# A change to a kernel

A Trainium2 kernel in Tile. Each change is traced through the code before it is run; then its result is given, and at the end why.

## The inputs

From the reference program:

~~~python
kernel_name = 'mk_adj_resnorm_d2_adj_64_948a06'
~~~

The reference program's inputs, by name, type and shape:

~~~text
x: float32 [128, 128, 64]
adj: float32 [128, 128, 128]
L0_gnn_W1: float32 [128, 192]
L0_gnn_b1: float32 [192]
L0_gnn_W2: float32 [192, 64]
L0_gnn_b2: float32 [64]
L1_gnn_W1: float32 [64, 64]
L1_gnn_b1: float32 [64]
L1_gnn_W2: float32 [64, 64]
L1_gnn_b2: float32 [64]
L1_gnn_W_ih: float32 [192, 64]
L1_gnn_b_ih: float32 [192]
L1_gnn_W_hh: float32 [192, 64]
L1_gnn_b_hh: float32 [192]
~~~

## The kernel

This version passes the check below.

~~~python
from contextlib import ExitStack
import concourse.bass as bass
import concourse.tile as tile
from concourse import mybir
from concourse.masks import make_identity, make_upper_triangular
from concourse._compat import with_exitstack
F32 = mybir.dt.float32
BF16 = mybir.dt.bfloat16
I32 = mybir.dt.int32
AF = mybir.ActivationFunctionType
ALU = mybir.AluOpType
AX = mybir.AxisListType
N = 128
F = 64
H = 192
HC = 96
G = 4
K = 64
W0 = 8
W1 = 4
C = 2
CH = 2
BIGR = 2.0 ** 23
EPS = 1e-5
PER = 100000
TIMETABLE = {
    "load": (-268618,), "masks": (-266066,), "ranks": (-232900, -232900), "degrees": (-257102, -254423),
    "turned": (-224742, -220574), "counts": (-234901,), "offsets": (-217678, -211964, -197704, -192380, -189932),
    "owners": (-35894, -35894), "places": (-179586, -177714),
    "pieces": (-221915, -212465, -212465, -212025, -212025, -210034, -207896, -206287, -204509, -201502, -201502),
    "others": (-93885, -63613), "values0": (-168677, -168312, -168312), "pick0": (-187243, -177588, -157318, -147219),
    "pick1": (-101562, -99096), "over0": (-86465, -86465), "over2": (-91716, -89070), "base0": (-71690,),
    "base1": (-115079,), "base2": (-74898,), "base3": (-66289,), "together0": (-90368, -86071, -54801),
    "sums0": (-16639, -16639, -6895), "joined0": (-42043,), "joined2": (-9054,),
    "together1": (-31159, -22707, -22707), "together2": (-54332, -29252, -26680), "sums2": (-10324, -7550, -6743),
    "together3": (-14410, -11697, -11388), "second": (1322, 1729, 6614, 12070, 12714, 14947), "turn": (17589, 19125),
    "message1": (22148, 22871), "message2": (24221, 25357), "message3": (34134, 47496),
    "gates": (52002, 52335, 59212, 59212, 60471, 61641),
    "update": (63484, 134926, 134926, 146356, 147450, 212137, 231447, 236648, 276814),
    "seed0": (-137838, -111380, -107532, -90909, -89996, -88760, -70167, -48540),
    "gather0": (-132826, -123102, -109699, -102053, -101463, -95122, -90696, -82750, -82750, -77811, -77618, -69952,
        -66122, -48012, -38905, -32104), "keep0": (-129922, -97944, -81962, -65602),
    "reduce": (-116740, -102949, -100299, -89511, -89215, -81357, -75312, -71801, -69013, -44762, -33692, -24596),
    "seed1": (-80653, -43141), "gather1": (-77673, -72671, -67801, -55447, -41338, -33923, -28108, -20295),
    "keep1": (-76545, -38998), "reduce1": (-70927, -59829, -52180, -31003, -23063, -16037),
}
SETUP = (-227883, -212853, -185033, -155144, -101231, 22249)
FIRST = {
    "load": (-236749, -176840), "masks": (-192323,), "ranks": (-160512, -153527), "degrees": (-172354, -159518),
    "turned": (-108605, -102394), "counts": (-146837,), "offsets": (-115482, -109556, -106790, -103472, -99536),
    "places": (-98687, -93949),
    "pieces": (-169807, -166786, -164278, -164278, -164278, -164278, -158634, -152826, -143767, -142875, -113691),
    "values0": (-148521, -139633, -130220), "pick0": (-141784, -133982, -133982, -103074), "pick1": (-92485, -74065),
    "over0": (-88306, -87641),
}
@with_exitstack
def adj_resnorm_kernel(
    ctx: ExitStack,
    tc: tile.TileContext,
    x: bass.AP,
    xT: bass.AP,
    adjT: bass.AP,
    w1: bass.AP,
    b1: bass.AP,
    w2: bass.AP,
    b2: bass.AP,
    g_w1: bass.AP,
    g_b1: bass.AP,
    g_w2: bass.AP,
    g_b2: bass.AP,
    w_ihT: bass.AP,
    b_ih: bass.AP,
    w_hhT: bass.AP,
    b_hh: bass.AP,
    out: bass.AP,
):
    nc = tc.nc
    NB = x.shape[1]
    ng = NB // G
    const = ctx.enter_context(tc.tile_pool(name="const", bufs=1))
    ident = const.tile([N, N], F32, name="ident")
    ident_h = const.tile([N, N], BF16, name="ident_h")
    minus = const.tile([N, N], BF16, name="minus")
    upper = const.tile([N, N], F32, name="upper")
    incl = const.tile([N, N], BF16, name="incl")
    incl2 = const.tile([N, N], BF16, name="incl2")
    strict = const.tile([N, N], BF16, name="strict")
    strict_w = const.tile([N, N], BF16, name="strict_w")
    halves = const.tile([N, 2], BF16, name="halves")
    ones_h = const.tile([N, N], BF16, name="ones_h")
    zeros = const.tile([N, 512], BF16, name="zeros")
    nhalf = const.tile([N, G], F32, name="nhalf")
    nseg_all = const.tile([N, NB], BF16, name="nseg_all")
    iota = const.tile([N, N], BF16, name="iota")
    step = const.tile([N, N], BF16, name="step")
    ramp = const.tile([N, W0 + W1, N], BF16, name="ramp")
    wab = const.tile([N, 2, H], F32, name="wab")
    wall = const.tile([N, 2 * H], F32, name="wall")
    w2c = const.tile([N, 2, F], F32, name="w2c")
    b1c = const.tile([N, 2], F32, name="b1c")
    b2bc = const.tile([N, F], F32, name="b2bc")
    NBI = H + 256 + F
    bias = const.tile([N, NBI], F32, name="bias")
    three = const.tile([N, NBI], BF16, name="three")
    bi = const.tile([N, H], F32, name="bi")
    b1r, bias3, gb2 = three[:, 0:H], three[:, H : H + 256], three[:, H + 256 : NBI]
    gw1 = const.tile([N, N], F32, name="gw1")
    gw2 = const.tile([N, N], F32, name="gw2")
    gb1 = const.tile([N, 1], F32, name="gb1")
    wm = const.tile([N, H], F32, name="wm")
    wx = const.tile([N, H], F32, name="wx")
    def each(t, n):
        return t.rearrange("p (o c) -> p o c", o=1).to_broadcast([t.shape[0], n, t.shape[1]])
    def three_rows(cs, piece, at):
        for c in range(3):
            nc.vector.tensor_copy(piece[:, cs], bias[:, cs])
            if c == 0:
                nc.vector.tensor_scalar(three[:, cs], piece[:, cs], at[:, c : c + 1], None, ALU.mult)
            else:
                nc.vector.scalar_tensor_tensor(
                    out=three[:, cs], in0=piece[:, cs], scalar=at[:, c : c + 1], in1=three[:, cs],
                    op0=ALU.mult, op1=ALU.add,
                )
            if c < 2:
                nc.vector.tensor_sub(bias[:, cs], bias[:, cs], piece[:, cs])
    def setup(ps_g, ps_w):
        def spread(t, src):
            nc.sync.dma_start(t, src.rearrange("(o n) -> o n", o=1).to_broadcast(list(t.shape)))
        for h in range(2):
            nc.sync.dma_start(wab[h * F : (h + 1) * F], w1.rearrange("(c f) h -> f c h", c=2))
        yield
        nc.vector.memset(bias, 0.0)
        nc.sync.dma_start(w2c[:, 0, :], w2[0:N])
        for h in range(2):
            nc.sync.dma_start(w2c[h * F : (h + 1) * F, 1, :], w2[N:H])
        spread(bias[0:3, 0:H], b1)
        spread(bias[F : F + 3, 0 : H - N], b1[N:H])
        spread(bias[F : F + 3, H - N : H], b1[0:N])
        nc.sync.dma_start(b1c[:, 0:1], b1[0:N].rearrange("(h o) -> h o", o=1))
        nc.sync.dma_start(b1c[0:F, 1:2], b1[N:H].rearrange("(h o) -> h o", o=1))
        make_identity(nc, ident)
        make_upper_triangular(nc, upper)
        nc.gpsimd.memset(nhalf, -0.5)
        for i in range(W0 + W1):
            nc.gpsimd.memset(ramp[:, i, :], 2.0 * i + 1.0)
        nc.vector.memset(ones_h, 1.0)
        nc.vector.memset(zeros, 0.0)
        nc.vector.memset(halves, 0.0)
        for h in range(2):
            nc.vector.memset(halves[h * K : (h + 1) * K, h : h + 1], 1.0)
        nc.vector.tensor_copy(ident_h, ident)
        nc.vector.tensor_scalar_mul(minus, ident, -1.0)
        nc.vector.tensor_sub(strict, upper, ident)
        nc.vector.scalar_tensor_tensor(out=incl2, in0=strict, scalar=2.0, in1=ident_h, op0=ALU.mult, op1=ALU.add)
        nc.vector.memset(incl2[0:K, K:N], 0.0)
        nc.vector.tensor_scalar_mul(strict_w, strict, -2.0 * W1)
        nc.vector.tensor_copy(incl, upper)
        nc.vector.tensor_copy(step, ident)
        nc.vector.tensor_sub(step[:, 1:N], ident[:, 1:N], ident[:, 0 : N - 1])
        at = const.tile([N, 3], F32, name="at")
        nc.vector.tensor_add(at, ident[:, 0:3], ident[:, F : F + 3])
        nc.vector.memset(gw1, 0.0)
        nc.vector.memset(gw2, 0.0)
        for i in range(3):
            p = ps_g.tile([N, 2, 512], F32, tag="g", name="pv")
            for c in range(2):
                nc.tensor.matmul(p[:, c, :], ones_h, zeros, start=True, stop=True)
        ips = ps_w.tile([N, N], F32, tag="w", name="ips")
        nc.tensor.matmul(ips, ones_h, strict, start=True, stop=True)
        yield
        nc.vector.tensor_add(wall[0:F, 0:H], wab[0:F, 0, :], wab[0:F, 1, :])
        nc.vector.tensor_scalar_mul(wall[0:F, H : 2 * H], wab[0:F, 1, :], -1.0)
        for o, c in ((0, slice(N, H)), (H - N, slice(0, N))):
            k = c.stop - c.start
            nc.vector.tensor_add(wall[F:N, o : o + k], wab[F:N, 0, c], wab[F:N, 1, c])
            nc.vector.tensor_scalar_mul(wall[F:N, H + o : H + o + k], wab[F:N, 1, c], -1.0)
        nc.vector.tensor_copy(iota, ips)
        yield
        piece = const.tile([N, NBI], BF16, name="piece")
        three_rows(slice(0, H), piece, at)
        yield
        for t, src in ((gw1, g_w1), (gw2, g_w2)):
            for h in range(2):
                nc.sync.dma_start(t[h * F : (h + 1) * F, h * F : (h + 1) * F], src)
        spread(bi, b_ih)
        spread(bias[:, H + F : H + 256], b_hh)
        spread(bias[:, H + 256 : NBI], g_b2)
        spread(b2bc, b2)
        for h in range(2):
            hs = slice(h * F, (h + 1) * F)
            nc.sync.dma_start(gb1[hs], g_b1.rearrange("(h o) -> h o", o=1))
            nc.sync.dma_start(wm[hs, 0:F], w_ihT[:, 128:H])
            nc.sync.dma_start(wm[hs, F:H], w_ihT[:, 0:128])
            nc.sync.dma_start(wx[hs, :], w_hhT)
        yield
        nc.vector.tensor_copy(bias[:, H : H + F], bi[:, 128:H])
        nc.vector.tensor_add(bias[:, H + F : 2 * H], bias[:, H + F : 2 * H], bi[:, 0:128])
        nc.vector.tensor_scalar_mul(bias[:, H + 256 : NBI], bias[:, H + 256 : NBI], 0.5)
        three_rows(slice(H, NBI), piece, at)
    def wide(t, n, w=F):
        return t.rearrange("p (g o) -> p g o", o=1).to_broadcast([N, n, w])
    def made(s, key, pool, shape, dtype, **how):
        if key not in s:
            s[key] = pool.tile(shape, dtype, **how)
        return s[key]
    def tail_parts(s, work, ps_w, n, store):
        name = s["name"]
        side = nc.vector if name == str(ng - 1) else nc.gpsimd
        def layernorm(y, tag, into):
            stats = work.tile([N, n, 6], F32, tag="st" + tag, name=f"stats{tag}_{name}")
            mv = work.tile([N, n, 2], F32, tag="mv" + tag, name=f"mv{tag}_{name}")
            for i in range(n):
                nc.vector.bn_stats(stats[:, i, :], y[:, i, :])
            for i in range(n):
                nc.vector.bn_aggr(mv[:, i, :], stats[:, i, :])
            yield
            ve = work.tile([N, n], F32, tag="ve" + tag, name=f"ve{tag}_{name}")
            nc.gpsimd.tensor_scalar(ve, mv[:, :, 1], EPS, None, ALU.add)
            nm = work.tile([N, n], F32, tag="nm" + tag, name=f"nm{tag}_{name}")
            nc.gpsimd.tensor_scalar(nm, mv[:, :, 0], -1.0, None, ALU.mult)
            rs = work.tile([N, n], F32, tag="rs" + tag, name=f"rs{tag}_{name}")
            nc.gpsimd.tensor_tensor(rs, ve, nhalf[:, 0:n], ALU.pow)
            yield
            nc.gpsimd.tensor_tensor(nm, nm, rs, ALU.mult)
            yield
            s[into] = work.tile([N, n, F], F32, tag=into, name=f"{into}_{name}")
            for i in range(n):
                nc.scalar.activation(
                    s[into][:, i, :], y[:, i, :], AF.Identity, bias=nm[:, i : i + 1], scale=rs[:, i : i + 1]
                )
        def filler(n):
            if name == str(ng - 1):
                p = s["spare"]
                for i in range(n):
                    nc.tensor.matmul(p, ones_h, zeros, start=True, stop=True)
        def second():
            ps = [ps_w.tile([N, 2, F], F32, tag="w", name=f"pw{name}") for h in range(2)]
            hm = s["hmT"]
            for i in range(n):
                nc.tensor.matmul(ps[i % 2][:, i // 2, :], hm[:, i // 2, i % 2, :], w2c[:, 0, :], start=i < 2, stop=False)
            yield
            for i in range(n):
                hs = slice(i % 2 * F, (i % 2 + 1) * F)
                nc.tensor.matmul(ps[i % 2][:, i // 2, :], hm[hs, i // 2, 2, :], w2c[hs, 1, :], start=False, stop=i >= 2)
            yield
            y = work.tile([N, n, F], F32, tag="y0", name=f"y0_{name}")
            for h in range(2):
                nc.vector.tensor_add(y[:, h:n:2, :], ps[h], s["t4"][:, h:n:2, :])
            filler(9)
            yield from layernorm(y, "0", "x1")
        def turn():
            p = ps_w.tile([N, 2, N], F32, tag="w", name=f"pt{name}")
            for i in range(2):
                nc.tensor.transpose(p[:, i, :], s["x1"][:, 2 * i : 2 * i + 2, :], ident)
            yield
            filler(2)
            s["x1T"] = work.tile([N, 2, N], F32, tag="x1T", name=f"x1T{name}")
            nc.scalar.copy(s["x1T"], p)
        def message1():
            p = ps_w.tile([N, 2, N], F32, tag="w", name=f"pm{name}")
            nc.tensor.matmul(p, gw1, s["x1T"], start=True, stop=True)
            yield
            filler(2)
            s["m1"] = work.tile([N, 2, N], F32, tag="m1", name=f"m1_{name}")
            nc.scalar.activation(s["m1"], p, AF.Relu, bias=gb1)
        def message2():
            p = ps_w.tile([N, n, F], F32, tag="w", name=f"pn{name}")
            nc.tensor.matmul(p, ones_h, each(gb2, n), start=True, stop=False)
            for i in range(2):
                nc.tensor.matmul(p[:, 2 * i : 2 * i + 2, :], s["m1"][:, i, :], gw2, start=False, stop=i == 1)
            yield
            filler(1)
            s["m2"] = work.tile([N, n, F], F32, tag="m2", name=f"m2_{name}")
            nc.scalar.activation(s["m2"], p, AF.Relu)
        def message3():
            p = ps_w.tile([N, 2, N], F32, tag="w", name=f"pa{name}")
            for i in range(2):
                for h in range(2):
                    nc.tensor.matmul(
                        p[h * F : (h + 1) * F, i, :], s["m2"][:, 2 * i + h, :], s["adjT"][:, 2 * i + h, :],
                        start=True, stop=True,
                    )
            yield
            filler(1)
            s["mT"] = work.tile([N, 2, N], F32, tag="mT", name=f"mT{name}")
            nc.scalar.activation(s["mT"], p, AF.Relu)
        def gates():
            ps = [ps_w.tile([N, 2, 256], F32, tag="w", name=f"pg{name}") for h in range(2)]
            hs = [slice(h * F, (h + 1) * F) for h in range(2)]
            for h in range(2):
                nc.tensor.matmul(ps[h], ones_h[hs[h]], each(bias3[hs[h]], 2), start=True, stop=False)
            for i in range(2):
                for h in range(2):
                    nc.tensor.matmul(ps[h][:, i, F:256], s["x1T"][hs[h], i, :], wx[hs[h]], start=False, stop=False)
                for h in range(2):
                    nc.tensor.matmul(ps[h][:, i, 0:H], s["mT"][hs[h], i, :], wm[hs[h]], start=False, stop=i == 1)
                yield
            s["rz"] = work.tile([N, n, 128], F32, tag="rz", name=f"rz{name}")
            s["n"] = work.tile([N, n, F], F32, tag="n", name=f"n_{name}")
            t = work.tile([N, n, F], F32, tag="rh", name=f"rh{name}")
            for h in range(2):
                gs = slice(h, n, 2)
                nc.scalar.activation(s["rz"][:, gs], ps[h][:, :, F:H], AF.Sigmoid)
                yield
                nc.vector.tensor_mul(t[:, gs], s["rz"][:, gs, 0:F], ps[h][:, :, H:256])
                nc.vector.tensor_add(s["n"][:, gs], ps[h][:, :, 0:F], t[:, gs])
                yield
        def update():
            t = work.tile([N, n, F], F32, tag="tn", name=f"tn{name}")
            nc.scalar.activation(t, s["n"], AF.Tanh)
            yield
            a = work.tile([N, n, F], F32, tag="ua", name=f"ua{name}")
            side.tensor_tensor(a, s["x1"], t, ALU.subtract)
            yield
            b = work.tile([N, n, F], F32, tag="ub", name=f"ub{name}")
            side.tensor_tensor(b, a, s["rz"][:, :, F:128], ALU.mult)
            yield
            c = work.tile([N, n, F], F32, tag="uc", name=f"uc{name}")
            side.tensor_tensor(c, b, t, ALU.add)
            yield
            y = work.tile([N, n, F], F32, tag="y1", name=f"y1_{name}")
            side.tensor_tensor(y, c, s["x1"], ALU.add)
            yield
            yield from layernorm(y, "1", "o")
            store(s["o"])
        parts = {"second": second, "turn": turn, "message1": message1, "message2": message2, "message3": message3}
        parts["gates"] = gates
        parts["update"] = update
        return parts
    with ExitStack() as fast:
        loads = fast.enter_context(tc.tile_pool(name="loads", bufs=4))
        prep = fast.enter_context(tc.tile_pool(name="prep", bufs=2))
        main = fast.enter_context(tc.tile_pool(name="main", bufs=4))
        work = fast.enter_context(tc.tile_pool(name="work", bufs=2))
        ps_g = fast.enter_context(tc.tile_pool(name="ps_g", bufs=3, space=bass.MemoryType.PSUM))
        ps_w = fast.enter_context(tc.tile_pool(name="ps_w", bufs=2, space=bass.MemoryType.PSUM))
        def loading(s):
            def part():
                g = s["g"]
                gs = slice(g * G, (g + 1) * G)
                s["adjT"] = loads.tile([N, G, N], F32, tag="adjT", name=f"adjT{g}")
                nc.sync.dma_start(s["adjT"], adjT[:, gs, :])
                if g == 0:
                    yield
                s["xT"] = loads.tile([N, 2, N], F32, tag="xT", name=f"xT{g}")
                for h in range(2):
                    nc.sync.dma_start(s["xT"][h * F : (h + 1) * F], xT[:, g * G + h : (g + 1) * G : 2, :])
                s["x"] = loads.tile([N, G, F], F32, tag="x", name=f"x{g}")
                nc.sync.dma_start(s["x"], x[:, gs, :])
                yield
            return part
        def prep_parts(s):
            g = s["g"]
            def masks():
                s["maskT"] = prep.tile([N, G, N], BF16, tag="maskT", name=f"maskT{g}", bufs=3)
                nc.gpsimd.tensor_scalar(s["maskT"], s["adjT"], 0.0, None, ALU.is_gt)
                yield
            def ranks():
                p = ps_w.tile([N, G, N], F32, tag="w", name=f"pc{g}")
                nc.tensor.matmul(p, incl2, s["maskT"], start=True, stop=True)
                yield
                s["rankT"] = prep.tile([N, G, N], BF16, tag="rankT", name=f"rankT{g}")
                nc.scalar.copy(s["rankT"], p)
            def degrees():
                p = ps_w.tile([N, G, 2], F32, tag="w", name=f"pd{g}")
                for i in range(G):
                    nc.tensor.matmul(p[:, i, :], s["maskT"][:, i, :], halves, start=True, stop=True)
                yield
                s["deg"] = prep.tile([N, G], F32, tag="deg", name=f"deg{g}", bufs=3)
                nc.vector.tensor_reduce(s["deg"], p, AX.X, ALU.add)
                s["larger"] = prep.tile([N, G], F32, tag="larger", name=f"larger{g}")
                nc.vector.tensor_reduce(s["larger"], p, AX.X, ALU.max)
            def counts():
                up = prep.tile([N, G], F32, tag="up", name=f"up{g}")
                less = (W1 - 1) / (2.0 * W1)
                nc.gpsimd.tensor_scalar(up, s["larger"], 1.0 / W1, less - float(W0) / W1, ALU.mult, ALU.add)
                rnd = prep.tile([N, G], F32, tag="rnd", name=f"rnd{g}")
                nc.gpsimd.tensor_scalar(rnd, up, less, BIGR, ALU.max, ALU.add)
                s["nseg"] = nseg_all[:, g * G : (g + 1) * G]
                nc.gpsimd.tensor_scalar(s["nseg"], rnd, BIGR, None, ALU.subtract)
                tot = prep.tile([N, G], F32, tag="tot", name=f"tot{g}")
                nc.gpsimd.tensor_scalar(tot, s["nseg"], 2.0 * W1, 2.0 * W0, ALU.mult, ALU.add)
                s["npad"] = prep.tile([N, G], F32, tag="npad", name=f"npad{g}")
                nc.gpsimd.tensor_tensor(s["npad"], tot, s["deg"], ALU.subtract)
                yield
            def offsets():
                p = ps_w.tile([N, 2, G], F32, tag="w", name=f"po{g}")
                for c, m in enumerate((strict, incl)):
                    nc.tensor.matmul(p[:, c, :], m, s["nseg"], start=True, stop=True)
                yield
                off = prep.tile([N, G], F32, tag="off", name=f"off{g}")
                nc.scalar.copy(off, p[:, 1, :])
                s["woff"] = prep.tile([N, G], BF16, tag="woff", name=f"woff{g}")
                nc.scalar.mul(s["woff"], p[:, 0, :], 2.0 * W1)
                yield
                s["till"] = prep.tile([N, G, N], BF16, tag="till", name=f"till{g}")
                for i in range(G):
                    nc.gpsimd.tensor_scalar(s["till"][:, i, :], iota, off[:, i : i + 1], None, ALU.is_lt)
                yield
                p = s["po"] = ps_w.tile([N, G, N], F32, tag="w", name=f"pp{g}")
                nc.tensor.matmul(p, step, s["till"], start=True, stop=True)
                yield
                s["own"] = prep.tile([N, G, N], BF16, tag="own", name=f"own{g}")
                nc.scalar.copy(s["own"], s["po"])
                s["own32"] = prep.tile([N, G, N], F32, tag="own32", name=f"own32_{g}")
                nc.scalar.copy(s["own32"], s["po"])
            def others():
                s["t4"] = prep.tile([N, G, F], F32, tag="t4", name=f"t4_{g}", bufs=3)
                nc.gpsimd.tensor_tensor(s["t4"], each(b2bc, G), wide(s["deg"], G), ALU.mult)
                yield
                nc.gpsimd.tensor_tensor(s["t4"], s["t4"], s["x"], ALU.add)
            def turned():
                p = ps_w.tile([N, G, N], BF16, tag="w", name=f"pr{g}")
                for i in range(G):
                    nc.tensor.transpose(p[:, i, :], s["rankT"][:, i, :], ident_h)
                yield
                s["rank"] = prep.tile([N, G, N], BF16, tag="rank", name=f"rank{g}")
                nc.scalar.copy(s["rank"], p)
            def owners():
                p = ps_w.tile([N, G, N], BF16, tag="w", name=f"pq{g}")
                for i in range(G):
                    nc.tensor.transpose(p[:, i, :], s["own"][:, i, :], ident_h)
                yield
                s["ownT"] = prep.tile([N, G, N], F32, tag="ownT", name=f"ownT{g}")
                nc.scalar.copy(s["ownT"], p)
            def places():
                p = ps_w.tile([N, G, N], F32, tag="w", name=f"ps{g}")
                nc.tensor.matmul(
                    p, ones_h, strict_w.rearrange("p (o n) -> p o n", o=1).to_broadcast([N, G, N]), start=True, stop=False
                )
                for i in range(G):
                    nc.tensor.matmul(
                        p[:, i, :], s["woff"][:, i : i + 1].to_broadcast([N, N]), s["own"][:, i, :], start=False, stop=False
                    )
                    nc.tensor.matmul(p[:, i, :], s["rank"][:, i, :], s["own"][:, i, :], start=False, stop=i == G - 1)
                yield
                s["place"] = prep.tile([N, G, N], BF16, tag="place", name=f"place{g}")
                nc.scalar.copy(s["place"], p)
            def equal(name, rows, src, first):
                n = rows.stop - rows.start
                nc.vector.tensor_tensor(
                    s[name][:, rows],
                    s[src].rearrange("p (o g) n -> p o g n", o=1).to_broadcast([N, n, G, N]),
                    ramp[:, first : first + n].rearrange("p (n o) r -> p n o r", o=1).to_broadcast([N, n, G, N]),
                    ALU.is_equal,
                )
            def pick0():
                s["pick0"] = prep.tile([N, W0, G, N], BF16, tag="pick0", name=f"pick0_{g}")
                for a in range(0, W0, 2 * C):
                    equal("pick0", slice(a, a + 2 * C), "rankT", a)
                    yield
                v = s["pick0"].rearrange("p (q h c) g n -> p q h c g n", q=2, h=2)
                for q in range(2):
                    nc.vector.tensor_tensor(v[:, q, 1], v[:, q, 1], v[:, q, 0], ALU.subtract)
                    yield
            def pick1():
                s["pick1"] = prep.tile([N, 2 * W1 - 1, G, N], BF16, tag="pick1", name=f"pick1_{g}")
                equal("pick1", slice(0, W1), "place", W0)
                yield
                p = s["pick1"]
                nc.vector.tensor_tensor(p[:, W1:], p[:, 1:W1], p[:, 0 : W1 - 1], ALU.subtract)
                yield
            def projected(ps, cols):
                for i in range(2):
                    for h in range(2):
                        ks = slice(h * F, (h + 1) * F)
                        nc.tensor.matmul(
                            ps[h][:, i, :], s["xT"][ks, i, :], wall[ks, cols], start=i == 0, stop=False,
                            skip_group_check=True,
                        )
            def values():
                ps = [ps_w.tile([N, 2, H], F32, tag="w", name=f"pu{g}") for h in range(2)]
                projected(ps, slice(0, H))
                for h in range(2):
                    ks = slice(h * F, (h + 1) * F)
                    nc.tensor.matmul(ps[h], ones_h[ks], each(b1r[ks], 2), start=False, stop=True, skip_group_check=True)
                yield
                for h in range(2):
                    u = made(s, "u", prep, [N, G, H], F32, tag="u", name=f"u{g}")
                    nc.scalar.copy(u[:, h::2, :], ps[h])
                    yield
            def pieces():
                p = ps_g.tile([N, 2, 512], F32, tag="g", name="pv")
                ps = [view(p)[:, h] for h in range(2)]
                projected(ps, slice(H, 2 * H))
                yield
                b = [prep.tile([N, G, H], BF16, tag=f"b{c}", name=f"b{c}_{g}") for c in range(3)]
                s["b0"], s["b1"], s["b2"] = b
                for c in range(3):
                    for h in range(2):
                        nc.scalar.copy(b[c][:, h::2, :], ps[h])
                        yield
                    for h in range(2 if c < 2 else 0):
                        nc.tensor.matmul(
                            ps[h], minus, b[c][:, h::2, :], start=False, stop=c == 1, skip_group_check=True
                        )
                        yield
            return {
                "masks": masks, "ranks": ranks, "degrees": degrees, "counts": counts, "offsets": offsets,
                "turned": turned, "owners": owners, "places": places, "pieces": pieces, "others": others,
                "pick0": pick0, "pick1": pick1, "values0": values,
            }
        nu = (W0 // C, W1)
        order = [(i, k) for i in range(G) for k in range(nu[0])], [(q, k) for q in range(G // 2) for k in range(nu[1])]
        def view(p):
            return p[:, :, 0 : C * H].rearrange("p c (b h) -> p c b h", b=C)
        def seeds(s, t):
            def part():
                for i, k in order[t]:
                    if k % (CH, W1)[t]:
                        continue
                    p = s["pv", t, i, k // CH if t == 0 else 0] = ps_g.tile([N, 2, 512], F32, tag="g", name="pv")
                    v = view(p)
                    if t:
                        src = s["us", i].rearrange("p (c b) h -> p c b h", c=1)
                    else:
                        src = s["u"][:, i, :].rearrange("p (c b h) -> p c b h", c=1, b=1)
                    nc.scalar.copy(v, src.to_broadcast(list(v.shape)))
                    yield
            return part
        def over(s, i0):
            def part():
                g = s["g"]
                p = ps_w.tile([N, 2, H], F32, tag="w", name=f"pz{g}")
                for i in range(2):
                    nc.tensor.matmul(
                        p[:, i, :], s["own32"][:, i0 + i, :], s["u"][:, i0 + i, :], start=True, stop=True
                    )
                yield
                us = main.tile([N, 2, H], F32, tag="us", name=f"us{g}")
                s["us", i0 // 2] = us
                nc.scalar.copy(us, p)
            return part
        def gathers(s, t):
            def part():
                for i, k in order[t]:
                    v = view(s["pv", t, i, k // CH if t == 0 else 0])
                    for j in range(C):
                        pick, gr = (s["pick1"][:, k and W1 - 1 + k, 2 * i + j, :], 2 * i + j) if t else (s["pick0"][:, C * k + j, i, :], i)
                        for c in range(3):
                            for h in range(2):
                                ks = slice(h * K, (h + 1) * K)
                                nc.tensor.matmul(
                                    v[:, h, j, :], pick[ks], s[f"b{c}"][ks, gr, :],
                                    start=False, stop=c == 2, skip_group_check=True,
                                )
                    yield
            return part
        def kept(s, t, i):
            if t:
                return s["acc1", i]
            return s["acc0", i // 2][:, i % 2]
        def keeps(s, t):
            def part():
                for i in range((G, G // 2)[t]):
                    if t:
                        s["acc1", i] = main.tile([N, 2, C, H], F32, tag="acc1", name=f"acc1_{s['g']}")
                    else:
                        made(s, ("acc0", i // 2), main, [N, 2, 2, C, H], F32, tag="acc0", name=f"acc0_{s['g']}")
                    nc.scalar.activation(kept(s, t, i), view(s["pv", t, i, 0]), AF.Relu)
                    yield
            return part
        def adds(s, t):
            def part():
                for i, k in order[t]:
                    if k:
                        a = kept(s, t, i)
                        nc.vector.scalar_tensor_tensor(
                            out=a, in0=view(s["pv", t, i, k // CH if t == 0 else 0]), scalar=0.0, in1=a,
                            op0=ALU.max, op1=ALU.add,
                        )
                        yield
            return part
        def base(s, i):
            def part():
                nb = s["nb", i] = main.tile([N, H], F32, tag="nb", name=f"nb{s['g']}")
                nc.scalar.activation(nb, s["u"][:, i, :], AF.Relu, scale=s["npad"][:, i : i + 1])
                yield
            return part
        def together(s, i):
            def part():
                f = kept(s, 0, i)
                nc.gpsimd.tensor_tensor(f[:, 0], f[:, 0], f[:, 1], ALU.add)
                yield
                nc.gpsimd.tensor_tensor(f[:, 0, 0], f[:, 0, 0], f[:, 0, 1], ALU.add)
                yield
                fs = made(s, ("fs", i // 2), main, [N, 2, H], F32, tag="fs", name=f"fs{s['g']}")
                nc.gpsimd.tensor_tensor(fs[:, i % 2], f[:, 0, 0], s["nb", i], ALU.subtract)
                yield
            return part
        def joined(s, q):
            def part():
                f = kept(s, 1, q)
                nc.gpsimd.tensor_tensor(f[:, 0], f[:, 0], f[:, 1], ALU.add)
                yield
            return part
        def sums(s, i0):
            def part():
                g, q = s["g"], i0 // 2
                p = ps_w.tile([N, 3, N], F32, tag="w", name=f"ph{g}")
                fs = s["fs", q].rearrange("p b h -> p (b h)")
                for i, c in ((0, 0), (1, 2), (2, 1)):
                    nc.tensor.matmul(
                        p[:, i, :], fs[:, c * N : (c + 1) * N], ident, start=i == 0, stop=False, is_transpose=True,
                        skip_group_check=True,
                    )
                yield
                a = kept(s, 1, q)
                for i in range(2):
                    nc.tensor.matmul(
                        p[:, i, :], a[:, 0, i, i * F : i * F + N], s["ownT"][:, i0 + i, :], start=False, stop=True,
                        skip_group_check=True,
                    )
                for i in range(2):
                    nc.tensor.matmul(
                        p[i * F : (i + 1) * F, 2, :], a[:, 0, i, (1 - i) * N : (1 - i) * N + F], s["ownT"][:, i0 + i, :],
                        start=False, stop=True, skip_group_check=True,
                    )
                yield
                hmT = made(s, "hmT", main, [N, 2, 3, N], F32, tag="hmT", name=f"hmT{g}", bufs=2)
                nc.scalar.copy(hmT[:, q], p)
            return part
        def spare(s):
            def part():
                s["spare"] = ps_g.tile([N, 2, 512], F32, tag="g", name="spare")[:, 0, :]
                yield
            return part
        states = [{"g": g, "name": str(g)} for g in range(ng)]
        def storer(g):
            return lambda o: nc.sync.dma_start(out[:, g * G : (g + 1) * G, :], o)
        plan = {}
        name, g, run = "setup", -1, setup(ps_g, ps_w)
        for t in SETUP:
            plan.setdefault(t, []).append(run)
        for g in range(ng):
            s = states[g]
            parts = {"load": loading(s), **prep_parts(s), **tail_parts(s, work, ps_w, G, storer(g))}
            for t in range(2):
                parts.update({f"seed{t}": seeds(s, t), f"gather{t}": gathers(s, t), f"keep{t}": keeps(s, t)})
                parts["reduce" if t == 0 else "reduce1"] = adds(s, t)
            if g == ng - 1:
                parts["spare"] = spare(s)
            for i in range(G):
                parts.update({f"base{i}": base(s, i), f"together{i}": together(s, i)})
            for i in (0, 2):
                parts.update({f"over{i}": over(s, i), f"sums{i}": sums(s, i), f"joined{i}": joined(s, i // 2)})
            if g == ng - 1:
                plan.setdefault(g * PER + TIMETABLE["reduce"][-1] + 1, []).append(parts["spare"]())
            for name, times in TIMETABLE.items():
                if g == 0 and name in FIRST:
                    times = FIRST[name] + times[len(FIRST[name]) :]
                run = parts[name]()
                for t in times:
                    plan.setdefault(g * PER + t, []).append(run)
        with tc.manual_schedule():
            for t in sorted(plan):
                for run in plan[t]:
                    next(run, None)
    with ExitStack() as slow:
        one = slow.enter_context(tc.tile_pool(name="one", bufs=1))
        ps_o = slow.enter_context(tc.tile_pool(name="ps_o", bufs=1, space=bass.MemoryType.PSUM))
        ps_t = slow.enter_context(tc.tile_pool(name="ps_t", bufs=2, space=bass.MemoryType.PSUM))
        pt = ps_o.tile([1, NB], F32, name="pt")
        nc.tensor.matmul(pt, ones_h[:, 0:1], nseg_all, start=True, stop=True)
        most = one.tile([1, 1], F32, name="most")
        nc.vector.tensor_reduce(most, pt, AX.X, ALU.max)
        most_i = one.tile([1, 1], I32, name="most_i")
        nc.vector.tensor_copy(most_i, most)
        flag = nc.values_load(most_i, min_val=0, max_val=N * N)
        with tc.If(flag > N):
            with tc.For_i(0, NB, 1) as b:
                bs = bass.ds(b, 1)
                s = {"name": "d", "adjT": one.tile([N, G, N], F32, name="d_adjT")}
                hmT = s["hmT"] = one.tile([N, 2, 3, N], F32, name="d_hmT")
                s["t4"] = one.tile([N, G, F], F32, name="d_t4")
                for t in (s["adjT"], hmT, s["t4"]):
                    nc.vector.memset(t, 0.0)
                nc.sync.dma_start(s["adjT"][:, 0:1], adjT[:, bs, :])
                s["x"] = one.tile([N, 1, F], F32, name="d_x")
                nc.sync.dma_start(s["x"], x[:, bs, :])
                dxT = one.tile([F, 1, N], F32, name="d_xT")
                nc.sync.dma_start(dxT, xT[:, bs, :])
                maskT = one.tile([N, N], BF16, name="d_maskT")
                nc.vector.tensor_scalar(maskT, s["adjT"][:, 0, :], 0.0, None, ALU.is_gt)
                pm = ps_o.tile([N, N], BF16, tag="m", name="d_pm")
                nc.tensor.transpose(pm, maskT, ident_h)
                mask = one.tile([N, N], BF16, name="d_mask")
                nc.vector.tensor_copy(mask, pm)
                deg = one.tile([N, 1], F32, name="d_deg")
                nc.vector.tensor_reduce(deg, mask, AX.X, ALU.add)
                pd = ps_o.tile([N, N], F32, tag="d", name="d_pd")
                nc.tensor.matmul(pd, ones_h, maskT, start=True, stop=True)
                degb = one.tile([N, N], F32, name="d_degb")
                nc.vector.tensor_copy(degb, pd)
                cs = [slice(0, N), slice(0, F)]
                u, nu, v, total = [], [], [], []
                for c in range(2):
                    k = cs[c].stop
                    for what, at in ((u, c * N), (v, H + c * N)):
                        p = ps_o.tile([N, N], F32, tag="d", name="d_p")
                        nc.tensor.matmul(p[cs[c]], wall[0:F, at : at + k], dxT[:, 0, :], start=True, stop=True)
                        t = one.tile([k, N], F32, name=f"d_uv{at}")
                        if at < H:
                            nc.vector.tensor_scalar(t, p[cs[c]], b1c[cs[c], c : c + 1], None, ALU.add)
                        else:
                            nc.vector.tensor_copy(t, p[cs[c]])
                        what.append(t)
                    t = one.tile([k, N], F32, name=f"d_nu{c}")
                    nc.vector.tensor_scalar_mul(t, u[c], -1.0)
                    nu.append(t)
                    total.append(one.tile([k, N], F32, name=f"d_acc{c}"))
                for j in range(N):
                    m = ps_o.tile([N, N], F32, tag="j", name="d_m", bufs=3)
                    nc.tensor.matmul(m, ident_h[:, j : j + 1].to_broadcast([N, N]), mask, start=True, stop=True)
                    for c in range(2):
                        o = one.tile([cs[c].stop, N], F32, tag=f"junk{c}", name="d_junk", bufs=2)
                        nc.vector.scalar_tensor_tensor(
                            out=o, in0=v[c], scalar=nu[c][:, j : j + 1], in1=m[cs[c]],
                            op0=ALU.max, op1=ALU.mult, accum_out=total[c][:, j : j + 1],
                        )
                for c in range(2):
                    t = one.tile([cs[c].stop, N], F32, tag=f"nd{c}", name="d_nd")
                    nc.vector.tensor_mul(t, u[c], degb[cs[c]])
                    nc.vector.tensor_add(t, t, total[c])
                    nc.vector.tensor_copy(hmT[cs[c], 0, 2 * c, :], t)
                nc.vector.scalar_tensor_tensor(
                    out=s["t4"][:, 0, :], in0=b2bc, scalar=deg, in1=s["x"][:, 0, :], op0=ALU.mult, op1=ALU.add
                )
                for part in tail_parts(s, one, ps_t, G, lambda o: nc.sync.dma_start(out[:, bs, :], o[:, 0:1])).values():
                    for _ in part():
                        pass
def kernel(**inputs):
    import numpy as np
    import concourse.bacc as bacc
    from concourse.bass_utils import run_bass_kernel_spmd
    a = {name: np.asarray(v) for name, v in inputs.items()}
    order = np.argsort([bin(i).count("1") % 2 for i in range(N)], kind="stable")
    a["x"] = a["x"][:, order]
    a["adj"] = a["adj"][:, order][:, :, order]
    laid = [
        ("x", a["x"].transpose(1, 0, 2)),
        ("xT", a["x"].transpose(2, 0, 1)),
        ("adjT", a["adj"].transpose(2, 0, 1)),
        ("w1", a["L0_gnn_W1"]),
        ("b1", a["L0_gnn_b1"]),
        ("w2", a["L0_gnn_W2"]),
        ("b2", a["L0_gnn_b2"]),
        ("g_w1", a["L1_gnn_W1"]),
        ("g_b1", a["L1_gnn_b1"]),
        ("g_w2", a["L1_gnn_W2"]),
        ("g_b2", a["L1_gnn_b2"]),
        ("w_ihT", a["L1_gnn_W_ih"].T),
        ("b_ih", a["L1_gnn_b_ih"]),
        ("w_hhT", a["L1_gnn_W_hh"].T),
        ("b_hh", a["L1_gnn_b_hh"]),
    ]
    nc = bacc.Bacc("TRN2", target_bir_lowering=False, num_devices=1)
    arrays, args = {}, []
    for name, v in laid:
        v = np.ascontiguousarray(v)
        arrays[f"in_{name}_dram"] = v
        args.append(
            nc.dram_tensor(f"in_{name}_dram", v.shape, mybir.dt.from_np(v.dtype), kind="ExternalInput").ap()
        )
    nb = a["x"].shape[0]
    args.append(nc.dram_tensor("out_dram", (N, nb, F), F32, kind="ExternalOutput").ap())
    with tile.TileContext(nc) as tc:
        adj_resnorm_kernel(tc, *args)
    r = run_bass_kernel_spmd(nc, [arrays], core_ids=[0])
    return np.ascontiguousarray(r.results[0]["out_dram"].transpose(1, 0, 2)[:, np.argsort(order)])
~~~

## The check

Each version is built for the chip and then run in the instruction-level simulator with its race detector on. The run must end, and the outputs must be finite and agree with the reference within bounds. A version can fail by a data race, a semaphore race, a deadlock, NaN or inf, wrong values, a read of memory that it has not written, or a refusal by the build. The simulator fills memory that was never written with NaN and refuses most reads of bytes that still belong to an earlier tile. Tile gives a tile its slot at its first write; tiles of one tag take their slots in the order in which the code first writes them, while other ready work may be reordered; a deadlock over slots is found when the kernel is built.

## Change 1, to the kernel above

~~~diff
--- before.py
+++ after.py
@@ -22,36 +22,31 @@
 CH = 2
 BIGR = 2.0 ** 23
 EPS = 1e-5
-PER = 100000
+PER = 10000
 TIMETABLE = {
-    "load": (-268618,), "masks": (-266066,), "ranks": (-232900, -232900), "degrees": (-257102, -254423),
-    "turned": (-224742, -220574), "counts": (-234901,), "offsets": (-217678, -211964, -197704, -192380, -189932),
-    "owners": (-35894, -35894), "places": (-179586, -177714),
-    "pieces": (-221915, -212465, -212465, -212025, -212025, -210034, -207896, -206287, -204509, -201502, -201502),
-    "others": (-93885, -63613), "values0": (-168677, -168312, -168312), "pick0": (-187243, -177588, -157318, -147219),
-    "pick1": (-101562, -99096), "over0": (-86465, -86465), "over2": (-91716, -89070), "base0": (-71690,),
-    "base1": (-115079,), "base2": (-74898,), "base3": (-66289,), "together0": (-90368, -86071, -54801),
-    "sums0": (-16639, -16639, -6895), "joined0": (-42043,), "joined2": (-9054,),
-    "together1": (-31159, -22707, -22707), "together2": (-54332, -29252, -26680), "sums2": (-10324, -7550, -6743),
-    "together3": (-14410, -11697, -11388), "second": (1322, 1729, 6614, 12070, 12714, 14947), "turn": (17589, 19125),
-    "message1": (22148, 22871), "message2": (24221, 25357), "message3": (34134, 47496),
-    "gates": (52002, 52335, 59212, 59212, 60471, 61641),
-    "update": (63484, 134926, 134926, 146356, 147450, 212137, 231447, 236648, 276814),
-    "seed0": (-137838, -111380, -107532, -90909, -89996, -88760, -70167, -48540),
-    "gather0": (-132826, -123102, -109699, -102053, -101463, -95122, -90696, -82750, -82750, -77811, -77618, -69952,
-        -66122, -48012, -38905, -32104), "keep0": (-129922, -97944, -81962, -65602),
-    "reduce": (-116740, -102949, -100299, -89511, -89215, -81357, -75312, -71801, -69013, -44762, -33692, -24596),
-    "seed1": (-80653, -43141), "gather1": (-77673, -72671, -67801, -55447, -41338, -33923, -28108, -20295),
-    "keep1": (-76545, -38998), "reduce1": (-70927, -59829, -52180, -31003, -23063, -16037),
+    "load": (-19000,), "masks": (-7000,), "ranks": (-2500, -2500), "degrees": (-5000, -4800), "turned": (-1200, -1000),
+    "counts": (-3000,), "offsets": (-800, -700, 500, 600, 700), "owners": (13600, 13800),
+    "places": (4500, 4800), "pieces": (2200, 2300, 2301, 2302, 2303, 2304, 2305, 2306, 2307, 2308, 2309), "others": (14000, 15000),
+    "values0": (-900, -850, -800),
+    "pick0": (-500, 2500, 4600, 5000), "pick1": (5000, 6300),
+    "over0": (7500,), "over2": (12000,),
+    "base0": (8000,), "base1": (8100,), "base2": (8200,), "base3": (8300,),
+    "together0": (14000, 14100, 14200), "sums0": (18100, 18150, 18170, 18200), "joined0": (15500,), "joined2": (19500,),
+    "together1": (15500, 15700, 15900), "together2": (17400, 17500, 17600), "sums2": (19600, 19700, 19750, 19800),
+    "together3": (19100, 19200, 19300),
+    "second": (20000, 20500, 20600, 20700, 20800, 20900), "turn": (21000, 21050), "message1": (21100, 21150),
+    "message2": (21200, 21250), "message3": (21300, 22000), "gates": (26000, 26200, 26400, 26600, 26700, 26800),
+    "update": (28000, 28100, 29000, 30000, 33000, 38000, 44000, 48000, 60000),
+    "seed0": (8400, 9400, 10900, 11900, 13400, 14400, 15900, 16900), "gather0": (8500, 9000, 9500, 10000, 11000, 11500, 12000, 12500, 13500, 14000, 14500, 15000, 16000, 16500, 17000, 17500), "keep0": (8750, 11250, 13750, 16250), "reduce": (9250, 9750, 10250, 11750, 12250, 12750, 14250, 14750, 15250, 16750, 17250, 17750),
+    "seed1": (12200, 17200), "gather1": (12300, 12700, 13100, 13500, 17300, 17700, 18100, 18500), "keep1": (12500, 17500), "reduce1": (12900, 13300, 13700, 17900, 18300, 18700),
 }
-SETUP = (-227883, -212853, -185033, -155144, -101231, 22249)
+SETUP = (-8001, -7999, -7610, -7370, -700, -690)
 FIRST = {
-    "load": (-236749, -176840), "masks": (-192323,), "ranks": (-160512, -153527), "degrees": (-172354, -159518),
-    "turned": (-108605, -102394), "counts": (-146837,), "offsets": (-115482, -109556, -106790, -103472, -99536),
-    "places": (-98687, -93949),
-    "pieces": (-169807, -166786, -164278, -164278, -164278, -164278, -158634, -152826, -143767, -142875, -113691),
-    "values0": (-148521, -139633, -130220), "pick0": (-141784, -133982, -133982, -103074), "pick1": (-92485, -74065),
-    "over0": (-88306, -87641),
+    "load": (-8000, -7998), "masks": (-7580,), "ranks": (-7520, -7515), "degrees": (-7389, -7388), "counts": (-7387,),
+    "offsets": (-7372, -7371, -7370, -7369, -7369), "turned": (-7359, -7358),
+    "values0": (-7368, -7367, -7367), "pieces": (-7366, -7365, -7364, -7364, -7363, -7363, -7363, -7363, -7363, -7363, -7363),
+    "places": (-7357, -7356), "pick0": (-7512, -7365, -7364, -7364),
+    "pick1": (-7352, -7352), "over0": (-7349,),
 }
 @with_exitstack
 def adj_resnorm_kernel(
@@ -526,10 +521,8 @@
                     nc.tensor.matmul(
                         p[:, i, :], s["own32"][:, i0 + i, :], s["u"][:, i0 + i, :], start=True, stop=True
                     )
-                yield
-                us = main.tile([N, 2, H], F32, tag="us", name=f"us{g}")
-                s["us", i0 // 2] = us
-                nc.scalar.copy(us, p)
+                s["us", i0 // 2] = p
+                yield
             return part
         def gathers(s, t):
             def part():
@@ -611,6 +604,7 @@
                         p[:, i, :], a[:, 0, i, i * F : i * F + N], s["ownT"][:, i0 + i, :], start=False, stop=True,
                         skip_group_check=True,
                     )
+                yield
                 for i in range(2):
                     nc.tensor.matmul(
                         p[i * F : (i + 1) * F, 2, :], a[:, 0, i, (1 - i) * N : (1 - i) * N + F], s["ownT"][:, i0 + i, :],
~~~

### Trace

1. Hunks in order.
 - Hunk 1 sets `PER` to 10000 and replaces every time in `TIMETABLE`, `SETUP` and `FIRST`. This moves the program order of all parts, and so the first writes of tags "w" (pool `ps_w`, 2 bufs) and "g" (pool `ps_g`, 3 bufs).
 - Hunk 2, in `over`, drops the SBUF tile `us` and its `nc.scalar.copy`. The PSUM tile `p` (tag "w") becomes `s["us", i0 // 2]`.
 - Hunk 3, in `sums`, adds a `yield` between the two matmul loops.

2. Do the generators get enough steps?
 - `pieces` yields once after `projected`. It then yields 4 times for c=0, 4 for c=1 and 2 for c=2, so 11 in all. Both tables list 11 times.
 - `offsets` has five parts and five times.
 - `values` needs three and has three.
 - `sums` now has four parts (transposes, first loop, second loop, copy) and four times, so `hmT` is written.
 - `over` now has one part and one time.
 - `update` has 9 times as before, and `gates` has six.
 No part is cut short.

3. Start-up for group 0: is anything read before it is written?
 - `SETUP` at -8001 and -7999 emits the constants, and at -7610 it emits `wall` and `iota`. `masks` at -7580 follows the `adjT` load at -8000.
 - `ranks` at -7515 writes `rankT` before `pick0` at -7512.
 - `three_rows(slice(0, H))` comes at -7370, before `values0` at -7368 reads `b1r`.
 - `offsets` finishes `own` and `own32` at -7369. `turned` writes `rank` at -7358, before `places` at -7357.
 - `over0` at -7349 reads `own32` (-7369) and `u` (finished at -7367).
 - The later biases come at -700 and -690, before group 0's `message2` at 21200.
 Every name has its writer first.

4. Steady order inside a group.
 - `seed0` 8400, `gather0` 8500, `keep0` 8750, `gather0` 9000 and `reduce` 9250 follow k=0, 1 correctly. The k=2, 3 half uses `seed0` 9400, gathers 9500 and 10000, and reduces 9750 and 10250.
 - `pick1` ends at 6300, before `gather1` at 12300.
 - `owners` (13600, 13800) precedes `sums0` at 18100. `joined0` (15500) and `together1` (15900) precede it too. `sums2` at 19600 follows `joined2` 19500 and `together3` 19300.
 Data order holds.

5. Tag "g", 3 slots.
 - Around 12200 the live tiles are group g's `seed0` tile from 11900 (last reduce 12750), its `seed1` tile from 12200, and the next group's `pieces` tile from 10000+2200=12200 to 12309.
 - That makes three. At equal times the earlier group is listed first, and the next `seed0` at 13400 finds slots free.
 `spare` is first written at 20600, by the last group's `second`, when no other tile of the tag is live. Three slots suffice.

6. Operand legality of the new `us`.
 - `seeds` with t=1 does `src = s["us", i].rearrange(...)` and then `nc.scalar.copy(v, src...)`, so ScalarE reads fp32 PSUM and writes fp32 PSUM.
 - The Trainium skill's PSUM page gives ScalarE both accesses, with 4-byte writes. Source and destination are in different banks.
 The operand is legal. The tile's lifetime is still open.

7. Lifetime of `us` on tag "w". `over0` writes at 7500 and the last reader is `seed1` at 12200. `over2` writes at 12000 and its last reader is `seed1` at 17200. For group 0, `FIRST` moves `over0` to -7349, so that tile is held from -7349 to 12200. One of only two "w" slots is therefore occupied throughout. Who needs two at once meanwhile?

8. Group 1's `values` runs at 10000-900=9100, 9150 and 9200.
 - At 9100 `projected` writes `ps[0]` and then `ps[1]` for i=0, again for i=1, and then the bias matmuls. The first reader, `nc.scalar.copy(u[:, h::2, :], ps[h])`, is emitted only at 9150.
 - In emitted order the live "w" tiles are group 0's us0, `ps[0]` and `ps[1]`: three tiles for two slots.
 - `ps[1]` can take a slot only after us0 is released (the `seed1` copy at 12200) or after `ps[0]` is released (the copy at 9150).
 - The copy of `ps[0]` needs its i=1 matmul, which sits behind `ps[1]`'s i=0 matmul on TensorE. The skill's TensorE page says MATMULs start and complete in program order.
 - The `seed1` copy on ScalarE sits behind the two `values` copies, and the PSUM page calls that queue strict FIFO.
 In the printed order this is a cycle.

9. Could reordering break the cycle? All of `ps[0]`'s matmuls and its copy could in principle run ahead of `ps[1]`'s first write. The instructions are traced inside `with tc.manual_schedule():`, whose definition is not printed, so whether it forbids that move cannot be read here. Does the passing table say anything? Modulo 100000 its two-tile users are `second` 1322..6614, `values` 31323..31688 and `gates` 52002..61641. No other "w" tile is live in any of those windows. Elsewhere at most two overlap, for example `message3` 34134..47496 with `degrees` 42898..45577. The old table therefore never needed a reorder, and proves nothing for a case that does.

10. Other places with the same count, with g ≥ 1.
 - The previous group's `second` (20000..20600) falls at 10000..10600 of group g, with us0 held. It writes `ps[i % 2]` alternately.
 - The `gates` pair, 26000..26800, falls at 16000..16800 with us2 held.
 - In the window 12000 to 12200 us0 and us2 fill both slots. `message3`'s reader falls at 12000, listed ahead of `over2`, so nothing else is live there.
 All three two-tile users collide with a held `us`.

11. The added `yield` in `sums`: 18150 and 18170 of group g fall at 8150 and 8170 of the next group, where only us0 and `ph` are live. It is harmless.

12. Weighing. Data order, "g" slots and operand rules close. The fault is the PSUM `us` held across `values`, `second` and `gates`, which asks three tiles of a two-slot tag. It is first met at group 1's `values`, while the kernel is being built. What remains uncertain is whether the schedule may run `ps[0]` to its end first, and that there is more than one group. The forecast is a slot deadlock.

Verdict before the run: it deadlocks (chance of passing: 21 in 100).

### Result

The version deadlocked.

~~~text
DeadlockException: Deadlock detected!
Tile adjT4_1012 (needed by I-1013, InstDMACopy from kernel.py::337) is waiting for a slot of tag 'adjT' of pool 'loads' (bufs=4); all of that tag's slots are held by adjT0_116, adjT1_107, adjT2_326, adjT3_474.
Tile pu1_401 (needed by I-403, InstMatmult from kernel.py::462) is waiting for a slot of tag 'w' of pool 'ps_w' (bufs=2); all of that tag's slots are held by pu1_400, pz0_296.
If the tiles on a line above must be live at the same time, raise bufs= for their tag or give some of them another tag.
  line 761, in kernel: with tile.TileContext(nc) as tc:
~~~

## Trying a fix

Step 8 found it: pz0_296 is `over0`'s held tile, pu1_400 and pu1_401 the `values` pair. Copy it to SBUF at once. Three more lifetimes outrun their slots: adjT4 (load 21000, release 21300), `nb` (18300, 19300) and `y1` (53000, 60000); retime those.

~~~diff
--- before.py
+++ after.py
@@ -25,5 +25,5 @@
 PER = 10000
 TIMETABLE = {
-    "load": (-19000,), "masks": (-7000,), "ranks": (-2500, -2500), "degrees": (-5000, -4800), "turned": (-1200, -1000),
+    "load": (-18500,), "masks": (-7000,), "ranks": (-2500, -2500), "degrees": (-5000, -4800), "turned": (-1200, -1000),
     "counts": (-3000,), "offsets": (-800, -700, 500, 600, 700), "owners": (13600, 13800),
     "places": (4500, 4800), "pieces": (2200, 2300, 2301, 2302, 2303, 2304, 2305, 2306, 2307, 2308, 2309), "others": (14000, 15000),
@@ -31,5 +31,5 @@
     "pick0": (-500, 2500, 4600, 5000), "pick1": (5000, 6300),
     "over0": (7500,), "over2": (12000,),
-    "base0": (8000,), "base1": (8100,), "base2": (8200,), "base3": (8300,),
+    "base0": (8000,), "base1": (8100,), "base2": (8200,), "base3": (9350,),
     "together0": (14000, 14100, 14200), "sums0": (18100, 18150, 18170, 18200), "joined0": (15500,), "joined2": (19500,),
     "together1": (15500, 15700, 15900), "together2": (17400, 17500, 17600), "sums2": (19600, 19700, 19750, 19800),
@@ -37,5 +37,5 @@
     "second": (20000, 20500, 20600, 20700, 20800, 20900), "turn": (21000, 21050), "message1": (21100, 21150),
     "message2": (21200, 21250), "message3": (21300, 22000), "gates": (26000, 26200, 26400, 26600, 26700, 26800),
-    "update": (28000, 28100, 29000, 30000, 33000, 38000, 44000, 48000, 60000),
+    "update": (28000, 28100, 29000, 30000, 33000, 38000, 44000, 48000, 52000),
     "seed0": (8400, 9400, 10900, 11900, 13400, 14400, 15900, 16900), "gather0": (8500, 9000, 9500, 10000, 11000, 11500, 12000, 12500, 13500, 14000, 14500, 15000, 16000, 16500, 17000, 17500), "keep0": (8750, 11250, 13750, 16250), "reduce": (9250, 9750, 10250, 11750, 12250, 12750, 14250, 14750, 15250, 16750, 17250, 17750),
     "seed1": (12200, 17200), "gather1": (12300, 12700, 13100, 13500, 17300, 17700, 18100, 18500), "keep1": (12500, 17500), "reduce1": (12900, 13300, 13700, 17900, 18300, 18700),
@@ -522,5 +522,7 @@
                         p[:, i, :], s["own32"][:, i0 + i, :], s["u"][:, i0 + i, :], start=True, stop=True
                     )
-                s["us", i0 // 2] = p
+                us = main.tile([N, 2, H], F32, tag="us", name=f"us{g}")
+                s["us", i0 // 2] = us
+                nc.scalar.copy(us, p)
                 yield
             return part
~~~

The `over` tile now dies in its own step, so `values`, `second` and `gates` never meet a third live "w" tile. The load at 21500 follows the adjT0 read, `base3` follows `together3`, and `y1` lives 19000 against two periods of 10000. The "us" tag returns with four slots, at most two live, as much SBUF as the passing version used. The remaining risk is a lifetime miscounted in the compressed table or an operand order it hides. Chance of passing: 82 in 100.

The patched version passed the check.

The run confirms that the patched version builds and passes; it was not run on a chip. The patch cures the fault for the check. It gives up what hunk 2 set out to do: `us` is again an SBUF tile of `main`, filled by a ScalarE copy. Only the `yield` that stood between the matmuls and that copy does not return; the copy now follows the matmuls in the same step. The compressed timetable stays, with three times moved. No run tested the `load`, `base3` or `update` edits alone, so none of them is proven necessary or sufficient.

## Why change 1 failed

The rule that decides is about slots: a tag's slot returns only after the last use of its tile, and where all of the tag's slots are held, the last use of some held tile must be reachable without the instruction that waits for a slot. Both ways out of this wait lay behind the waiting matmul, one on TensorE and the other through ScalarE's in-order queue. Before the change, `nc.scalar.copy(us, p)` protected these lines: it freed the slot long before `seeds` read the values.

On a chip. The build stops while the instructions are being ordered, so no program exists and nothing reaches a chip.

The trace in hindsight. Steps 7 and 8 decided it, and both hold.

Step 9 rested on `tc.manual_schedule()`, whose definition is left out. The result settles that doubt: no reorder freed the first `pu1` tile. The doubt of step 12 about more than one group also closes, since adjT4 means at least five groups.

The further collisions of step 10, `second` and `gates` against a held `us`, were never met by themselves; the patched version lacks them, its `us` being in SBUF.

The trace did not examine the slots of `loads`, nor those of `nb` and `y1`. In emitted order each of the three asked for one tile more than its tag has slots. The patch retimed them together with the main repair, so the runs do not show whether any of them would have stopped the build alone.

To carry over. When a change keeps a PSUM tile alive until a much later reader instead of copying it to SBUF, list every part of its own and the neighbouring groups that takes a tile of that tag between its first write and that reader. Where the tiles live at once outnumber the slots, check that some held slot can be freed without the instruction that waits for it.
